# A change to a kernel

A Trainium2 kernel in raw Bass. Each change is traced through the code before it is run; then its result is given, and at the end why.

## The inputs

From the reference program:

~~~python
kernel_name = 'mk_adaln_ffn_d2_seqx_r4_24f8ba'
~~~

The reference program's inputs, by name, type and shape:

~~~text
x: float32 [64, 64, 1024]
itok_B_0_15: int32 [64]
itok_B_3_7: int32 [64]
L0_cond_weights: float32 [16, 64, 64]
L0_ffn_W_base: float32 [1024, 1024]
L0_ffn_b_base: float32 [1024]
L0_ffn_W_gate: float32 [8, 1024]
L0_ffn_A: float32 [8, 16, 1024]
L0_ffn_B: float32 [8, 1024, 16]
L1_cond_weight: float32 [8, 1024, 1024]
L1_ffn_A: float32 [8, 16, 1024]
L1_ffn_B: float32 [8, 1024, 16]
L1_ffn_Wr: float32 [8, 1024]
L1_ffn_br: float32 [8]
~~~

## The kernel

This version passes the check below. Parts that the changes do not touch are left out, as marked.

~~~python
from contextlib import ExitStack
import concourse.bass as bass
from concourse import mybir
F32 = mybir.dt.float32
F32R = mybir.dt.float32r
I32 = mybir.dt.int32
U32 = mybir.dt.uint32
ALU = mybir.AluOpType
ACT = mybir.ActivationFunctionType
AX = mybir.AxisListType
P = 128
SAMPLES = 64
CH = 64
D = 1024
KC = D // P
TOKENS = SAMPLES * CH
T = 512
ROUNDS = TOKENS // T
TILES = T // P
PER = T // CH
CONDS = 16
EXPERTS = 8
RANK = 16
HR = EXPERTS * RANK
HG = HR + EXPERTS
L1_SCALE = 16.0
UNITS = EXPERTS * KC
STAGE = KC
# ... lines 29 to 34 stand in the diff
            return ctx.enter_context(nc.sbuf_tensor(name, shape, dt))
        def ps(name):
            return ctx.enter_context(nc.psum_tensor(name, [P, T], F32))
        def sem(name):
            return ctx.enter_context(nc.semaphore(name))
        w_hi = sb("w_hi", [P, KC, D], F32R)
        with nc.sbuf_tensor("w_raw", [P, KC, D], F32) as w_raw:
            pass
        w_lo = sb("w_lo", [P, KC, D], F32R)
        with nc.sbuf_tensor("g_raw", [P, KC, 2, HG], F32) as g_raw:
            pass
        g_hl = sb("g_hl", [P, KC, 2, HG], F32R)
        b0_hi = sb("b0_hi", [P, D], F32R)
        with nc.sbuf_tensor("b0_raw", [P, D], F32) as b0_raw:
            pass
        b0_lo = sb("b0_lo", [P, D], F32R)
        b1_hi = sb("b1_hi", [P, D], F32R)
        with nc.sbuf_tensor("b1_raw", [P, D], F32) as b1_raw:
            pass
        b1_lo = sb("b1_lo", [P, D], F32R)
        yT = sb("yT", [P, 2, KC, T], F32R)
        x_rows = sb("x_rows", [P, TILES, D], F32)
        with nc.sbuf_tensor("stage", [P, STAGE, D], F32) as stage:
            pass
        xT = sb("xT", [P, 4, HALF, T], F32)
        with nc.sbuf_tensor("ag1_raw", [P, KC, HG], F32) as ag1_raw:
            pass
        x1T = sb("x1T", [P, 2, KC, 2, CH], F32R)
        adapter = sb("adapter", [P, SLOTS, KC, 2, HG], F32R)
        hwT = sb("hwT", [P, 2, T], F32R)
        lwT = sb("lwT", [P, 2, T], F32R)
        wc = sb("wc", [P, TILES, P], F32)
        identity = sb("identity", [P, P], F32)
        hg = sb("hg", [P, TILES, HG], F32)
        lg = sb("lg", [P, TILES, HG], F32)
        rows = sb("rows", [P, TILES, HR], F32)
        low_hi = sb("low_hi", [P, HG], F32)
        low_lo = sb("low_lo", [P, HG], F32)
        bias_cols = sb("bias_cols", [P, KC], F32)
        br_rows = sb("br_rows", [P, EXPERTS], F32)
# ... lines 75 to 83 left out
        top_d = sb("top_d", [P, TILES, 2], F32)
        top_exp = sb("top_exp", [P, TILES, 2], F32)
# ... lines 86 to 91 left out
        logits1 = sb("logits1", [P, TILES, EXPERTS], F32)
        max1 = sb("max1", [P, TILES], F32)
        below1 = sb("below1", [P, TILES, EXPERTS], F32)
        exp1 = sb("exp1", [P, TILES, EXPERTS], F32)
        sum1 = sb("sum1", [P, TILES], F32)
        inv1 = sb("inv1", [P, TILES], F32)
        inv16 = sb("inv16", [P, TILES], F32)
        score = sb("score", [P, TILES, EXPERTS], F32)
        scratch = x_rows[0:1, 0, :]
        EE = EXPERTS * EXPERTS
        asks = scratch[:, 0:EXPERTS * SAMPLES].rearrange("p (e s) -> p e s", e=EXPERTS)
        lower = scratch[:, 512:512 + EE].rearrange("p (e j) -> p e j", e=EXPERTS)
        pairs = scratch[:, 576:576 + EE].rearrange("p (j e) -> p j e", j=EXPERTS)
# ... lines 105 to 110 left out
        base_ps = [ps(f"base_ps{n}") for n in range(4)]
        mix_ps = [ps(f"mix_ps{n}") for n in range(2)]
        low_ps = ps("low_ps")
        out_ps = ps("out_ps")
        hg_banks = [mix_ps[0], mix_ps[1], low_ps, out_ps]
        low_banks = [low_ps, out_ps]
        ids_landed = sem("ids_landed")
        small_landed = sem("small_landed")
# ... lines 119 to 123 left out
        folded_stored = [sem(f"folded_stored{p}") for p in range(2)]
        plan_step = sem("plan_step")
        const_set = sem("const_set")
        expert_no_set = sem("expert_no_set")
# ... lines 128 to 133 stand in the diff
        wc_landed = sem("wc_landed")
        xT_landed = [sem(f"xT_landed{h}") for h in range(4)]
        stored = [sem(f"stored{h}") for h in range(4)]
        adapter_landed = [sem(f"adapter_landed{s}") for s in range(SLOTS)]
# ... lines 138 to 142 left out
        route_step = sem("route_step")
        top_exp_done = sem("top_exp_done")
        hwT_done = sem("hwT_done")
        hwT_hi_done = sem("hwT_hi_done")
        hwT_lo_done = sem("hwT_lo_done")
        main_done = sem("main_done")
        x1_done = sem("x1_done")
# ... lines 150 to 153 left out
        lg_done = sem("lg_done")
        score_step = sem("score_step")
        exp1_done = sem("exp1_done")
        lwT_done = sem("lwT_done")
        lwT_hi_done = sem("lwT_hi_done")
        lwT_lo_done = sem("lwT_lo_done")
        out_done = sem("out_done")
        final_done = sem("final_done")
# ... lines 162 to 169 stand in the diff
            return 2 * per * q + (per * r + n)
        def every_other(q, r, per):
            return per * q + (per * (r // 2) + per)
        def adapters_in_use(eng):
            eng.wait_ge(plan_step, PLAN_STEPS)
            return eng.value_load(plan[0:1, EXPERTS:EXPERTS + 1], min_val=2, max_val=EXPERTS)
        def adapter_at(eng, n):
            return eng.value_load(plan[0:1, bass.ds(n, 1)], min_val=0, max_val=EXPERTS - 1)
        def first_adapter(eng):
            eng.wait_ge(ids_landed, 16)
            return eng.value_load(ids[0:1, SAMPLES:SAMPLES + 1], min_val=0, max_val=EXPERTS - 1)
        def chunk(r, n):
            return xT[:, (2 * r + n // HALF) % 4, n % HALF, :]
# ... lines 183 to 186 left out
        def _(sp):
            def load_unit(e, c):
                sp.dma_start(stage[:, c, :], w1[bass.ds(KC * e + c, 1), :, :].rearrange("a p n -> (a p) n")
                             ).then_inc(unit_landed[c], 16)
            def load_x(q, r):
                for t in range(TILES):
                    sp.dma_start(x_rows[:, t, :], x[bass.ds(at(q, r, TILES, t), 1), :, :].rearrange("a p n -> (a p) n")
                                 ).then_inc(x_landed, 16)
            def load_wc(q, r):
                for i in range(PER):
                    no = sp.value_load(ids[0:1, bass.ds(at(q, r, PER, i), 1)], min_val=0, max_val=CONDS - 1)
                    half = slice((i % 2) * CH, (i % 2 + 1) * CH)
                    sp.dma_start(wc[half, i // 2, half], w_cond[bass.ds(no, 1), :, :].rearrange("a p n -> (a p) n")
                                 ).then_inc(wc_landed, 16)
            def load_w(k, half, many=1):
                cols = slice(half * T, (half + 1) * T)
                sp.dma_start(w_raw[:, k:k + many, cols], w0[:, k:k + many, cols]
                             ).then_inc(w_landed[k if half == 0 else KC + k // 2], 16)
            def load_xT(q, r, p):
                h = half_of(r, p)
# ... lines 207 to 218 stand in the diff
                    load_x(q, r + 1)
                    load_wc(q, r + 1)
                if l0:
                    load_xT(q, r, 0)
                    load_xT(q, r, 1)
                if l1:
                    for pair in range(4):
                        store_out(q, r - 1, pair)
            sp.dma_start(ids[:, SAMPLES:], adapter_ids).then_inc(ids_landed, 16)
            sp.dma_start(ag1_raw[:, :, :].rearrange("p k n -> p (k n)"), ag1).then_inc(ag1_landed, 16)
# ... lines 229 to 249 stand in the diff
            sp.dma_start(b1_raw[:, :], b1).then_inc(b_landed[1], 16)
            for p in range(2):
                sp.wait_ge(folded_stored[p], 16 * total)
            iteration(0, 0, l1=False)
            with sp.Fori(0, (ROUNDS - 2) // 2) as q:
# ... lines 255 to 263 stand in the diff
                pe.matmul(dst, st_hi, mv_lo, start=start, stop=False, skip_group_check=True)
                pe.matmul(dst, st_lo, mv_hi, start=False, stop=False, skip_group_check=True)
                return pe.matmul(dst, st_hi, mv_hi, start=False, stop=stop, skip_group_check=True)
            def fold(n):
                for c in range(KC):
                    pe.wait_ge(unit_landed[c], 16 * n + 16)
                    pe.wait_ge(unit_copied, KC * n + c + 1)
                    for oc in range(KC):
                        mm = pe.matmul(base_ps[c % BANKS][:, 0:HG], stage[:, c, oc * P:(oc + 1) * P],
                                       ag1_raw[:, oc, :], start=(oc == 0), stop=(oc == KC - 1))
                    mm.then_inc(unit_done, 1)
            def mix(q, r, k):
                if k == 0:
                    pe.wait_ge(x_landed, at(q, r, 16 * TILES, 16 * TILES))
                    pe.wait_ge(wc_landed, at(q, r, 16 * PER, 16 * PER))
                if k >= 2:
                    pe.wait_ge(yT_lo_done, at(q, r, KC, k - 1))
                for t in range(TILES):
                    mm = pe.matmul(mix_ps[k % 2][:, t * P:(t + 1) * P], x_rows[:, t, k * P:(k + 1) * P], wc[:, t, :],
                                   start=True, stop=True, skip_group_check=True)
                mm.then_inc(yT_done, 1)
            def gates(q, r):
                for t in range(TILES):
                    tile = slice(t * P, (t + 1) * P)
                    if t >= 2 and (r >= 1 or not isinstance(q, int)):
                        pe.wait_ge(final_done, at(q, r - 2, KC, 2 * KC - 1 + t - 2))
                    for k in range(KC):
                        if t == 0 and k in (0, KC - 1):
                            pe.wait_ge(yT_lo_done, at(q, r, KC, KC - 1 if k == 0 else KC))
                        pe.matmul(hg_banks[t][:, 0:2 * HG], yT[:, 0, k, tile], g_hl[:, k, :, :].rearrange("p h n -> p (h n)"),
                                  start=(k == 0), stop=False, skip_group_check=True)
# ... lines 295 to 321 stand in the diff
                                   start=(k == 0), stop=(k == KC - 1))
                mm.then_inc(low_done, 1)
            def turn_hw(q, r):
                pe.wait_ge(route_step, at(q, r, ROUTE_STEPS, ROUTE_STEPS))
# ... lines 326 to 353 stand in the diff
                        make_low(q, r - 1, k, low_banks)
                    if k == 5:
                        turn_hw(q, r)
# ... lines 357 to 385 stand in the diff
            pe.wait_ge(side_lo, SIDES)
# ... lines 387 to 401 stand in the diff
            act.dma_start(br_rows[:, :], br.partition_broadcast(P)).then_inc(small_landed, 16)
            act.dma_start(bias_cols[:, :], bias).then_inc(small_landed, 16)
            act.wait_ge(const_set, 5)
            act.activation(one_col[:, :], identity[:, 0:1], ACT.Exp)
            def take_unit(n, c, again):
                act.wait_ge(unit_done, KC * n + c + 1 + STAGE)
                if again:
                    act.wait_ge(folded_stored[c // HALF], 16 * n)
                if again or c >= 4:
                    act.wait_ge(folded_lo, KC * n + c - 3)
                act.copy(adapter[:, 0, c, 0, :], base_ps[c % BANKS][:, 0:HG])
                act.copy(hg[:, c % 4, :], base_ps[c % BANKS][:, 0:HG]).then_inc(unit_copied, 1)
            def take_adapter(n, e, again):
                for p in range(2):
                    half = slice(p * HALF, (p + 1) * HALF)
                    for c in range(p * HALF, (p + 1) * HALF):
                        take_unit(n, c, again)
                    act.wait_ge(folded_lo, KC * n + (p + 1) * HALF)
                    act.dma_start(folded[bass.ds(e, 1), :, half, :, :].rearrange("a p k h n -> (a p) k h n").bitcast(F32),
                                  adapter[:, 0, half, :, :].bitcast(F32)).then_inc(folded_stored[p], 16)
            def yT_high(q, r, k):
# ... lines 423 to 456 stand in the diff
            e = first_adapter(act)
            take_adapter(0, e, False)
            total = adapters_in_use(act)
            with act.Fori(1, total) as n:
                e = adapter_at(act, n)
                take_adapter(n, e, True)
            for k in range(KC):
                yT_high(0, 0, k)
            iteration(0, 0, l1=False)
            with act.Fori(0, (ROUNDS - 2) // 2) as q:
# ... lines 467 to 473 stand in the diff
                last = dve.memset(expert_no[:, e:e + 1], float(e))
            last.then_inc(expert_no_set, 1)
            dve.memset(max1[:, :], 0.0).then_inc(low_done, PER)
            dve.memset(inv16[:, :], 0.0).then_inc(final_done, KC)
            dve.memset(top_inv[:, :], 0.0).then_inc(unit_done, STAGE)
            dve.memset(inv1[:, :], 0.0).then_inc(unit_copied, BANKS)
            for h in range(4):
                dve.memset(sum1[:, h:h + 1], 0.0).then_inc(stored[h], 32)
# ... lines 482 to 484 left out
            over_e = [1, EXPERTS, EXPERTS]
            e_rows = expert_no[0:1, :].unsqueeze(2).to_broadcast(over_e)
            e_cols = expert_no[0:1, :].unsqueeze(1).to_broadcast(over_e)
# ... lines 488 to 490 left out
            plan_after(dve.tensor_tensor(asks[:, :, :], ids_f[:, :].unsqueeze(1).to_broadcast([1, EXPERTS, SAMPLES]),
                                         expert_no[0:1, :].unsqueeze(2).to_broadcast([1, EXPERTS, SAMPLES]),
                                         ALU.is_equal), 2)
            plan_after(dve.reduce_max(used[:, :], asks[:, :, :], AX.X), 3)
            plan_after(dve.tensor_scalar(not_first[:, :], expert_no[0:1, :], ids_f[:, 0:1], None,
                                         ALU.not_equal), 4)
            plan_after(dve.tensor_tensor(used[:, :], used[:, :], not_first[:, :], ALU.mult), 5)
            plan_after(dve.tensor_tensor(lower[:, :, :], e_cols, e_rows, ALU.is_le), 6)
            plan_after(dve.tensor_tensor(lower[:, :, :], lower[:, :, :],
                                         used[:, :].unsqueeze(1).to_broadcast(over_e), ALU.mult), 7)
            plan_after(dve.reduce_sum(used_before[:, :], lower[:, :, :], AX.X), 8)
            plan_after(dve.tensor_tensor(used_no[:, :], used[:, :], expert_no[0:1, :], ALU.mult), 9)
# ... lines 503 to 510 left out
            def split(hi, lo, raw, landed, n):
                dve.wait_ge(landed, 16)
                dve.tensor_copy(hi, raw).then_inc(side_hi, 1)
                dve.wait_ge(side_hi, n + 1)
                dve.tensor_tensor(lo, raw, hi, ALU.subtract).then_inc(side_lo, 1)
# ... lines 516 to 523 left out
            def x1T_low(q, r, i):
                for p in range(2):
                    dve.wait_ge(x1T_hi_done, at(q, r, 2 * PER, 2 * i + p + 1))
                    half = slice(p * HALF, (p + 1) * HALF)
                    dve.tensor_tensor(x1T[:, i % 2, half, 1, :], xT[:, half_of(r, p), :, i * CH:(i + 1) * CH],
                                      x1T[:, i % 2, half, 0, :], ALU.subtract).then_inc(x1T_lo_done, 1)
            def routing(q, r):
                def after(n):
                    dve.wait_ge(route_step, at(q, r, ROUTE_STEPS, n))
                def step(instruction):
                    instruction.then_inc(route_step, 1)
                over = [P, TILES, EXPERTS]
                dve.wait_ge(hg_copied, at(q, r, TILES, TILES))
                step(dve.reduce_max(max0[:, :], hg[:, :, HR:HG], AX.X))
                for t in range(TILES):
                    step(dve.max(top8[:, t, :], hg[:, t, HR:HG]))
                after(5)
                step(dve.tensor_tensor(top_d[:, :, :], top8[:, :, 0:2],
                                       max0[:, :].unsqueeze(2).to_broadcast([P, TILES, 2]), ALU.subtract))
                for t in range(TILES):
                    step(dve.max_index(top_at[:, t, :], top8[:, t, :], hg[:, t, HR:HG]))
# ... lines 545 to 547 left out
                step(dve.tensor_tensor(route_a[:, :, :], expert_no[:, :].unsqueeze(1).to_broadcast(over),
                                       top_no[:, :, 0:1].to_broadcast(over), ALU.is_equal))
                step(dve.tensor_tensor(route_b[:, :, :], expert_no[:, :].unsqueeze(1).to_broadcast(over),
                                       top_no[:, :, 1:2].to_broadcast(over), ALU.is_equal))
                dve.wait_ge(top_exp_done, at(q, r, 1, 1))
                step(dve.reduce_sum(top_sum[:, :], top_exp[:, :, :], AX.X))
                after(14)
                step(dve.reciprocal(top_inv[:, :], top_sum[:, :]))
                after(15)
                step(dve.tensor_tensor(top_w[:, :, :], top_exp[:, :, :],
                                       top_inv[:, :].unsqueeze(2).to_broadcast([P, TILES, 2]), ALU.mult))
                after(16)
                step(dve.tensor_tensor(route_a[:, :, :], route_a[:, :, :], top_w[:, :, 0:1].to_broadcast(over), ALU.mult))
                step(dve.tensor_tensor(route_b[:, :, :], route_b[:, :, :], top_w[:, :, 1:2].to_broadcast(over), ALU.mult))
                after(18)
                step(dve.tensor_tensor(route[:, :, :], route_a[:, :, :], route_b[:, :, :], ALU.add))
                after(19)
                step(dve.tensor_tensor(rows[:, :, :].rearrange("p t (e k) -> p t e k", k=RANK),
# ... lines 566 to 573 stand in the diff
                    half = slice(part * CH, (part + 1) * CH)
                    dve.reduce_sum(name[mine, :], bank[half, 0:2 * HG].rearrange("p (h n) -> p n h", h=2), AX.X
                                   ).then_inc(halves_summed, 1)
                dve.wait_ge(halves_summed, at(q, r, 2 * PER, 2 * i + 2))
# ... lines 578 to 625 stand in the diff
                copy_hg(q, r, 1)
                if l1:
                    x1T_low(q, r - 1, 1)
                copy_hg(q, r, 2)
                copy_hg(q, r, 3)
                routing(q, r)
                if l1:
                    for i in range(2, PER):
                        x1T_low(q, r - 1, i)
                        sum_low(q, r - 1, i - 2)
                hwT_low(q, r)
                if l1:
                    sum_low(q, r - 1, PER - 2)
# ... lines 639 to 645 stand in the diff
                    yT_low(q, r + 1, 0)
                    yT_low(q, r + 1, 1)
                if l1:
                    lwT_low(q, r - 1)
                for k in range(2, KC):
# ... lines 651 to 668 stand in the diff
                      HALF1 + k // 2)
            split(b1_hi[:, :], b1_lo[:, :], b1_raw[:, :], b_landed[1], SIDES - 1)
            dve.wait_ge(const_set, 5)
            dve.wait_ge(small_landed, 48)
            iteration(0, 0, l1=False)
# ... lines 674 to 692 stand in the diff
            pool.memset(wc[:, :, :], 0.0).then_inc(const_set, 2)
            pool.wait_ge(const_set, 3)
            pool.affine_select(out=identity[:, :], in_=identity[:, :], compare_op=ALU.not_equal, fill=1.0,
                               base=0, pattern=[[-1, P]], channel_multiplier=1).then_inc(const_set, 2)
            def low_of_adapter(n):
                for c in range(KC):
                    pool.wait_ge(unit_copied, KC * n + c + 1 + BANKS)
                    pool.tensor_tensor(adapter[:, 0, c, 1, :], hg[:, c % 4, :], adapter[:, 0, c, 0, :], ALU.subtract
# ... lines 701 to 705 left out
            def load_adapter(q, r, i):
                e = pool.value_load(ids[0:1, bass.ds(at(q, r, PER, SAMPLES + i), 1)], min_val=0, max_val=EXPERTS - 1)
                if i >= SLOTS:
                    pool.wait_ge(low_done, at(q, r, PER, PER + i - SLOTS + 1))
                elif r >= 1 or not isinstance(q, int):
                    pool.wait_ge(low_done, at(q, r - 1, PER, PER + (7, 8, 6)[i]))
                pool.dma_start(adapter[:, i % SLOTS, :, :, :], folded[bass.ds(e, 1), :, :, :, :].rearrange("a p k h n -> (a p) k h n")
                             ).then_inc(adapter_landed[i % SLOTS], 16)
            def iteration(q, r, l0=True, l1=True):
                if l1:
                    for i in range(SLOTS, PER):
                        load_adapter(q, r - 1, i)
# ... lines 718 to 723 stand in the diff
            iteration(0, 0, l1=False)
            with pool.Fori(0, (ROUNDS - 2) // 2) as q:
                for r in (1, 2):
                    iteration(q, r)
            iteration(0, ROUNDS - 1)
            iteration(0, ROUNDS, l0=False)
def unpack(got):
    got = got.reshape(ROUNDS, KC // 2, P, 2, T).transpose(0, 4, 1, 3, 2)
    return got.reshape(SAMPLES, CH, D)
def kernel(**inputs):
# ... lines 734 to 740 left out
    g0 = np.concatenate([get("L0_ffn_A").reshape(HR, D), get("L0_ffn_W_gate")], axis=0)
    ag1 = np.concatenate([get("L1_ffn_A").reshape(HR, D), get("L1_ffn_Wr")], axis=0)
    w1 = get("L1_cond_weight").reshape(EXPERTS, KC, P, KC, P).transpose(0, 3, 2, 1, 4).reshape(UNITS, P, D)
    x_turned = get("x").reshape(ROUNDS, T, 2, HALF, P).transpose(0, 2, 4, 3, 1).reshape(2 * ROUNDS, P, HALF, T)
    arrays = {
# ... lines 746 to 750 left out
        "w0": chunked(get("L0_ffn_W_base").T, D).reshape(P, KC, D),
# ... lines 752 to 771 left out
~~~

## The check

Each version is built for the chip and then run in the instruction-level simulator with its race detector on. The run must end, and the outputs must be finite and agree with the reference within bounds. A version can fail by a data race, a semaphore race, a deadlock, NaN or inf, wrong values, a read of memory that it has not written, or a refusal by the build. The simulator fills memory that was never written with NaN and refuses most reads of bytes that still belong to an earlier tile.

## Change 1, to the kernel above

~~~diff
--- before.py
+++ after.py
@@ -29,6 +29,9 @@
 BANKS = 4
 SLOTS = 3
 HALF = KC // 2
+WARM = 24
+A, B = slice(0, T // 2), slice(T // 2, T)
+ALL = slice(0, T)
 def build(nc, x, x_turned, cond_ids, adapter_ids, w_cond, w0, g0, bias, b0, w1, ag1, b1, br, folded, out):
     with ExitStack() as ctx:
         def sb(name, shape, dt):
@@ -128,6 +131,8 @@
         g_landed = sem("g_landed")
         w_landed = [sem(f"w_landed{n}") for n in range(KC + 4)]
         b_landed = [sem(f"b_landed{n}") for n in range(2)]
+        g_split_hi = sem("g_split_hi")
+        g_split = sem("g_split")
         side_hi = sem("side_hi")
         side_lo = sem("side_lo")
         x_landed = sem("x_landed")
@@ -162,8 +167,8 @@
         PLAN_STEPS = 14
         ROUTE_STEPS = 20
         SCORE_STEPS = 8
-        SIDES = 1 + KC + 1 + 4 + 1
-        HALF0 = 1 + KC
+        SIDES = KC + 1 + 4 + 1
+        HALF0 = KC
         B0_SPLIT = HALF0 + 1
         HALF1 = B0_SPLIT
         def at(q, r, per, n=0):
@@ -207,12 +212,12 @@
                 sp.wait_ge(stored[h], every_other(q, r, 32))
                 sp.dma_start(xT[:, h, :, :], x_turned[bass.ds(at(q, r, 2, p), 1), :, :, :].rearrange("a p k n -> (a p) k n")
                              ).then_inc(xT_landed[h], 16)
-            def store_out(q, r, pair):
+            def store_out(q, r, pair, toks=ALL):
                 h = half_of(r, pair // 2)
-                sp.wait_ge(final_done, at(q, r, KC, KC + 2 * pair + 2))
+                sp.wait_ge(final_done, at(q, r + (toks == B), KC, KC + 2 * pair + 2))
                 two = slice(2 * (pair % 2), 2 * (pair % 2) + 2)
-                sp.dma_start(out[bass.ds(at(q, r, 4, pair), 1), :, :, :].rearrange("a p k n -> (a p) k n"), xT[:, h, two, :]
-                             ).then_inc(stored[h], 16)
+                sp.dma_start(out[bass.ds(at(q, r, 4, pair), 1), :, :, toks].rearrange("a p k n -> (a p) k n"),
+                             xT[:, h, two, toks]).then_inc(stored[h], 16)
             def iteration(q, r, l0=True, l1=True, ahead=True):
                 if ahead:
                     sp.wait_ge(yT_done, at(q, r + 1, KC))
@@ -229,21 +234,19 @@
             e = first_adapter(sp)
             for c in range(KC):
                 load_unit(e, c)
+            sp.wait_ge(const_set, 5)
+            sp.wait_ge(small_landed, 48)
+            load_wc(0, 0)
             total = adapters_in_use(sp)
-            load_x(0, 0)
-            sp.dma_start(g_raw[:, :, 1, :], g0).then_inc(g_landed, 16)
-            for k in range(HALF):
-                load_w(k, 0)
             with sp.Fori(1, total) as n:
                 e = adapter_at(sp, n)
                 for c in range(KC):
                     sp.wait_ge(unit_done, KC * n + c + 1)
                     load_unit(e, c)
-            for k in range(HALF, KC):
+            load_x(0, 0)
+            sp.dma_start(g_raw[:, :, 1, :], g0).then_inc(g_landed, 16)
+            for k in range(KC):
                 load_w(k, 0)
-            sp.wait_ge(const_set, 5)
-            sp.wait_ge(small_landed, 48)
-            load_wc(0, 0)
             sp.dma_start(b0_raw[:, :], b0).then_inc(b_landed[0], 16)
             for k in range(0, KC, 2):
                 load_w(k, 1, 2)
@@ -255,9 +258,11 @@
                 for r in (1, 2):
                     iteration(q, r)
             iteration(0, ROUNDS - 1, ahead=False)
-            iteration(0, ROUNDS, l0=False, ahead=False)
+            for toks in (A, B):
+                for pair in range(4):
+                    store_out(0, ROUNDS - 1, pair, toks)
             for h in range(4):
-                sp.wait_ge(stored[h], 32 * ROUNDS // 2 + 32)
+                sp.wait_ge(stored[h], 32 * ROUNDS // 2 + 32 + (32 if h >= 2 else 0))
         @block.tensor
         def _(pe):
             def product(dst, st_hi, st_lo, mv_hi, mv_lo, start, stop):
@@ -295,27 +300,31 @@
                         mm = pe.matmul(hg_banks[t][:, 0:HG], yT[:, 1, k, tile], g_hl[:, k, 0, :],
                                        start=False, stop=(k == KC - 1), skip_group_check=True)
                     mm.then_inc(hg_done, 1)
-            def base(q, r, half, k):
+            def base(q, r, half, k, toks=ALL):
+                bank = ALL if toks == ALL else (A, B)[half]
                 for n in range(4):
                     if k == 0:
-                        if half == 1:
+                        if toks == B:
+                            pe.wait_ge(x1_done, at(q, r, KC, HALF * half + n + 1))
+                        elif half == 1 and toks == ALL:
                             pe.wait_ge(x1_done, at(q, r, KC, n + 1))
-                        elif r >= 1 or not isinstance(q, int):
+                        elif half == 0 and (r >= 1 or not isinstance(q, int)):
                             pe.wait_ge(x1_done, at(q, r - 1, KC, HALF + n + 1))
                     cols = slice((HALF * half + n) * P, (HALF * half + n + 1) * P)
-                    product(base_ps[n][:, :], w_hi[:, k, cols], w_lo[:, k, cols], yT[:, 0, k, :], yT[:, 1, k, :],
-                            k == 0, False)
-            def delta(half):
+                    product(base_ps[n][:, bank], w_hi[:, k, cols], w_lo[:, k, cols], yT[:, 0, k, toks],
+                            yT[:, 1, k, toks], k == 0, False)
+            def delta(half, toks=ALL):
+                bank = ALL if toks == ALL else (A, B)[half]
                 for n in range(4):
                     cols = slice((HALF * half + n) * P, (HALF * half + n + 1) * P)
-                    product(base_ps[n][:, :], b0_hi[:, cols], b0_lo[:, cols], hwT[:, 0, :], hwT[:, 1, :], False, True
-                            ).then_inc(main_done, 1)
+                    product(base_ps[n][:, bank], b0_hi[:, cols], b0_lo[:, cols], hwT[:, 0, toks], hwT[:, 1, toks],
+                            False, True).then_inc(main_done, 1)
             def make_low(q, r, i, banks):
                 pe.wait_ge(adapter_landed[i % SLOTS], 16 * at(q, r, (3, 3, 2)[i % SLOTS], i // SLOTS + 1))
                 pe.wait_ge(x1T_lo_done, at(q, r, 2 * PER, 2 * i + 2))
-                if i >= len(banks):
-                    pe.wait_ge(lg_done, at(q, r, PER, i - len(banks) + 1))
-                bank = banks[i % len(banks)]
+                if i >= 2:
+                    pe.wait_ge(lg_done, at(q, r, PER, i - 1))
+                bank = banks[i % 2]
                 for k in range(KC):
                     mm = pe.matmul(bank[:, 0:2 * HG], x1T[:, i % 2, k, :, :].rearrange("p h n -> p (h n)"),
                                    adapter[:, i % SLOTS, k, :, :].rearrange("p h n -> p (h n)"),
@@ -326,28 +335,28 @@
                 for t in range(TILES):
                     mm = pe.transpose(mix_ps[0][:, t * P:(t + 1) * P], rows[:, t, :], identity[:, :])
                 mm.then_inc(hwT_done, 1)
-            def turn_lw(q, r):
+            def turn_lw(q, r, tiles=range(TILES)):
                 pe.wait_ge(score_step, at(q, r, SCORE_STEPS, SCORE_STEPS))
-                for t in range(TILES):
+                for t in tiles:
                     mm = pe.transpose(low_ps[:, t * P:(t + 1) * P], rows[:, t, :], identity[:, :])
                 mm.then_inc(lwT_done, 1)
-            def make_out(q, r, n, bank, free):
+            def make_out(q, r, n, bank, free, toks=ALL):
                 if n == 0:
                     pe.wait_ge(lwT_lo_done, at(q, r, 1, 1))
                 if free:
                     pe.wait_ge(final_done, at(q, r, KC, KC + free))
                 cols = slice(n * P, (n + 1) * P)
-                product(bank[:, :], b1_hi[:, cols], b1_lo[:, cols], lwT[:, 0, :], lwT[:, 1, :], True, True
+                product(bank, b1_hi[:, cols], b1_lo[:, cols], lwT[:, 0, toks], lwT[:, 1, toks], True, True
                         ).then_inc(out_done, 1)
-            def iteration(q, r, l1=True, ahead=True):
+            def iteration(q, r, l1=True, ahead=True, toks=ALL):
                 first = isinstance(q, int) and r == 0
                 if first:
-                    pe.wait_ge(side_lo, 1)
+                    pe.wait_ge(g_split, 1)
                 gates(q, r)
                 for k in range(KC):
                     if first:
-                        pe.wait_ge(side_lo, 2 + k)
-                    base(q, r, 0, k)
+                        pe.wait_ge(side_lo, 1 + k)
+                    base(q, r, 0, k, toks)
                     if l1:
                         if k < 2:
                             pe.wait_ge(hg_copied, at(q, r, TILES, TILES))
@@ -357,29 +366,31 @@
                 pe.wait_ge(hwT_lo_done, at(q, r, 1, 1))
                 if first:
                     pe.wait_ge(side_lo, B0_SPLIT)
-                delta(0)
+                delta(0, toks)
                 for k in range(KC):
                     if first:
                         pe.wait_ge(side_lo, HALF1 + k // 2 + 1)
-                    base(q, r, 1, k)
+                    base(q, r, 1, k, toks)
                     if ahead:
                         mix(q, r + 1, k)
                     if l1 and k == 1:
                         turn_lw(q, r - 1)
                     if l1 and k >= 2:
-                        make_out(q, r - 1, k - 2, out_ps, k - 2)
-                if l1:
-                    make_out(q, r - 1, KC - 2, low_ps, 0)
-                delta(1)
-                if l1:
-                    make_out(q, r - 1, KC - 1, out_ps, KC - 2)
+                        make_out(q, r - 1, k - 2, out_ps[:, :], k - 2)
+                if l1:
+                    make_out(q, r - 1, KC - 2, low_ps[:, :], 0)
+                delta(1, toks)
+                if l1:
+                    make_out(q, r - 1, KC - 1, out_ps[:, :], KC - 2)
+            pe.wait_ge(const_set, 5)
+            for _ in range(WARM):
+                pe.transpose(mix_ps[0][:, 0:P], identity[:, :], identity[:, :])
             pe.wait_ge(ag1_landed, 16)
             fold(0)
             total = adapters_in_use(pe)
             with pe.Fori(1, total) as n:
                 fold(n)
             pe.wait_ge(unit_copied, KC * total + BANKS)
-            pe.wait_ge(const_set, 5)
             for k in range(KC):
                 mix(0, 0, k)
             iteration(0, 0, l1=False)
@@ -387,15 +398,27 @@
             with pe.Fori(0, (ROUNDS - 2) // 2) as q:
                 for r in (1, 2):
                     iteration(q, r)
-            iteration(0, ROUNDS - 1, ahead=False)
-            for i in range(PER):
-                if i == 0:
-                    pe.wait_ge(final_done, KC * ROUNDS)
-                make_low(0, ROUNDS - 1, i, low_banks)
-            turn_lw(0, ROUNDS - 1)
-            pe.wait_ge(x1_done, KC * ROUNDS)
+            last = ROUNDS - 1
+            iteration(0, last, ahead=False, toks=A)
+            for k in range(KC):
+                base(0, last, 0, k, B)
+                if 2 <= k < 2 + HALF:
+                    if k < 4:
+                        pe.wait_ge(final_done, KC * ROUNDS - 1 + k - 2)
+                    make_low(0, last, k - 2, low_banks)
+            delta(0, B)
+            for k in range(KC):
+                base(0, last, 1, k, B)
+                if k == 1:
+                    turn_lw(0, last, range(TILES // 2))
+                for n in ((), (), (0,), (1, 2), (3, 4), (5, 6), (7,), ())[k]:
+                    make_out(0, last, n, (out_ps, low_ps)[n % 2][:, A], max(n - 1, 0), A)
+            delta(1, B)
+            for i in range(HALF, PER):
+                make_low(0, last, i, mix_ps)
+            turn_lw(0, ROUNDS, range(TILES // 2, TILES))
             for n in range(KC):
-                make_out(0, ROUNDS - 1, n, base_ps[n % 4], max(n - 3, 0))
+                make_out(0, ROUNDS, n, base_ps[n % 4][:, A], max(n - 3, 0), B)
         @block.scalar
         def _(act):
             act.dma_start(ids[:, 0:SAMPLES], cond_ids).then_inc(small_landed, 16)
@@ -423,34 +446,37 @@
                 act.wait_ge(yT_done, at(q, r, KC, k + 1))
                 act.copy(yT[:, 0, k, :], mix_ps[k % 2][:, :]).then_inc(yT_hi_done, 1)
             def x1T_high(q, r, i):
-                if i == 0:
-                    act.wait_ge(x1_done, at(q, r, KC, KC))
+                last = isinstance(q, int) and r == ROUNDS - 1
+                if i == 0 or i == HALF and last:
+                    act.wait_ge(x1_done, at(q, r + (i == HALF), KC, KC))
                 act.wait_ge(low_done, at(q, r, PER, PER + i - 1))
                 for p in range(2):
                     act.copy(x1T[:, i % 2, p * HALF:(p + 1) * HALF, 0, :], xT[:, half_of(r, p), :, i * CH:(i + 1) * CH]
                              ).then_inc(x1T_hi_done, 1)
-            def iteration(q, r, l0=True, l1=True, ahead=True):
+            def score_exp(q, r, tiles=slice(0, TILES)):
+                act.wait_ge(score_step, at(q, r, SCORE_STEPS, 3))
+                act.activation(exp1[:, tiles, :], below1[:, tiles, :], ACT.Exp).then_inc(exp1_done, 1)
+            def lwT_high(q, r, toks=ALL):
+                act.wait_ge(lwT_done, at(q, r, 1, 1))
+                act.copy(lwT[:, 0, toks], low_ps[:, toks]).then_inc(lwT_hi_done, 1)
+            def iteration(q, r, l1=True, ahead=True):
                 if l1:
                     x1T_high(q, r - 1, 0)
                     x1T_high(q, r - 1, 1)
-                if l0:
-                    act.wait_ge(route_step, at(q, r, ROUTE_STEPS, 6))
-                    act.activation(top_exp[:, :, :], top_d[:, :, :], ACT.Exp).then_inc(top_exp_done, 1)
+                act.wait_ge(route_step, at(q, r, ROUTE_STEPS, 6))
+                act.activation(top_exp[:, :, :], top_d[:, :, :], ACT.Exp).then_inc(top_exp_done, 1)
                 if l1:
                     for i in range(2, PER):
                         x1T_high(q, r - 1, i)
-                if l0:
-                    act.wait_ge(hwT_done, at(q, r, 1, 1))
-                    act.copy(hwT[:, 0, :], mix_ps[0][:, :]).then_inc(hwT_hi_done, 1)
-                if l1:
-                    act.wait_ge(score_step, at(q, r - 1, SCORE_STEPS, 3))
-                    act.activation(exp1[:, :, :], below1[:, :, :], ACT.Exp).then_inc(exp1_done, 1)
+                act.wait_ge(hwT_done, at(q, r, 1, 1))
+                act.copy(hwT[:, 0, :], mix_ps[0][:, :]).then_inc(hwT_hi_done, 1)
+                if l1:
+                    score_exp(q, r - 1)
                 if ahead:
                     yT_high(q, r + 1, 0)
                     yT_high(q, r + 1, 1)
                 if l1:
-                    act.wait_ge(lwT_done, at(q, r - 1, 1, 1))
-                    act.copy(lwT[:, 0, :], low_ps[:, :]).then_inc(lwT_hi_done, 1)
+                    lwT_high(q, r - 1)
                 if ahead:
                     for k in range(2, KC):
                         yT_high(q, r + 1, k)
@@ -467,7 +493,11 @@
                 for r in (1, 2):
                     iteration(q, r)
             iteration(0, ROUNDS - 1, ahead=False)
-            iteration(0, ROUNDS, l0=False, ahead=False)
+            for p in range(2):
+                for i in range(p * HALF, (p + 1) * HALF):
+                    x1T_high(0, ROUNDS - 1, i)
+                score_exp(0, ROUNDS - 1 + p, slice(2 * p, 2 * p + 2))
+                lwT_high(0, ROUNDS - 1 + p, (A, B)[p])
         @block.vector
         def _(dve):
             for e in range(EXPERTS):
@@ -566,8 +596,8 @@
                                        hg[:, :, 0:HR].rearrange("p t (e k) -> p t e k", k=RANK),
                                        route[:, :, :].unsqueeze(3).to_broadcast([P, TILES, EXPERTS, RANK]),
                                        ALU.mult))
-            def sum_low(q, r, i):
-                bank = low_banks[i % 2]
+            def sum_low(q, r, i, banks=low_banks):
+                bank = banks[i % 2]
                 mine = slice((i % 2) * CH, (i % 2 + 1) * CH)
                 dve.wait_ge(low_done, at(q, r, PER, PER + i + 1))
                 for part, name in enumerate((low_hi, low_lo)):
@@ -578,48 +608,54 @@
                 dve.tensor_tensor(lg[mine, i // 2, :], low_hi[mine, :], low_lo[mine, :], ALU.add).then_inc(lg_done, 1)
             def score_after(q, r, n):
                 dve.wait_ge(score_step, at(q, r, SCORE_STEPS, n))
-            def score_logits(q, r):
-                over = [P, TILES, EXPERTS]
-                dve.wait_ge(lg_done, at(q, r, PER, PER))
-                dve.tensor_tensor(logits1[:, :, :], lg[:, :, HR:HG], br_rows[:, :].unsqueeze(1).to_broadcast(over), ALU.add
-                                  ).then_inc(score_step, 1)
+            def score_logits(q, r, t0=0, t1=TILES):
+                tiles = slice(t0, t1)
+                over = [P, t1 - t0, EXPERTS]
+                dve.wait_ge(lg_done, at(q, r - (t0 > 0), PER, t1 * PER // TILES))
+                dve.tensor_tensor(logits1[:, tiles, :], lg[:, tiles, HR:HG],
+                                  br_rows[:, :].unsqueeze(1).to_broadcast(over), ALU.add).then_inc(score_step, 1)
                 score_after(q, r, 1)
-                dve.reduce_max(max1[:, :], logits1[:, :, :], AX.X).then_inc(score_step, 1)
+                dve.reduce_max(max1[:, tiles], logits1[:, tiles, :], AX.X).then_inc(score_step, 1)
                 score_after(q, r, 2)
-                dve.tensor_tensor(below1[:, :, :], logits1[:, :, :], max1[:, :].unsqueeze(2).to_broadcast(over),
-                                  ALU.subtract).then_inc(score_step, 1)
-            def scoring(q, r):
-                over = [P, TILES, EXPERTS]
+                dve.tensor_tensor(below1[:, tiles, :], logits1[:, tiles, :],
+                                  max1[:, tiles].unsqueeze(2).to_broadcast(over), ALU.subtract).then_inc(score_step, 1)
+            def scoring(q, r, t0=0, t1=TILES):
+                tiles = slice(t0, t1)
+                over = [P, t1 - t0, EXPERTS]
                 dve.wait_ge(exp1_done, at(q, r, 1, 1))
-                dve.reduce_sum(sum1[:, :], exp1[:, :, :], AX.X).then_inc(score_step, 1)
+                dve.reduce_sum(sum1[:, tiles], exp1[:, tiles, :], AX.X).then_inc(score_step, 1)
                 score_after(q, r, 4)
-                dve.reciprocal(inv1[:, :], sum1[:, :]).then_inc(score_step, 1)
+                dve.reciprocal(inv1[:, tiles], sum1[:, tiles]).then_inc(score_step, 1)
                 score_after(q, r, 5)
-                dve.tensor_scalar(inv16[:, :], inv1[:, :], L1_SCALE, None, ALU.mult).then_inc(score_step, 1)
+                dve.tensor_scalar(inv16[:, tiles], inv1[:, tiles], L1_SCALE, None, ALU.mult).then_inc(score_step, 1)
                 score_after(q, r, 6)
-                dve.tensor_tensor(score[:, :, :], exp1[:, :, :], inv16[:, :].unsqueeze(2).to_broadcast(over), ALU.mult
-                                  ).then_inc(score_step, 1)
+                dve.tensor_tensor(score[:, tiles, :], exp1[:, tiles, :], inv16[:, tiles].unsqueeze(2).to_broadcast(over),
+                                  ALU.mult).then_inc(score_step, 1)
                 score_after(q, r, 7)
-                dve.tensor_tensor(rows[:, :, :].rearrange("p t (e k) -> p t e k", k=RANK),
-                                  lg[:, :, 0:HR].rearrange("p t (e k) -> p t e k", k=RANK),
-                                  score[:, :, :].unsqueeze(3).to_broadcast([P, TILES, EXPERTS, RANK]),
+                dve.tensor_tensor(rows[:, tiles, :].rearrange("p t (e k) -> p t e k", k=RANK),
+                                  lg[:, tiles, 0:HR].rearrange("p t (e k) -> p t e k", k=RANK),
+                                  score[:, tiles, :].unsqueeze(3).to_broadcast([P, t1 - t0, EXPERTS, RANK]),
                                   ALU.mult).then_inc(score_step, 1)
             def hwT_low(q, r):
                 dve.wait_ge(hwT_hi_done, at(q, r, 1, 1))
                 dve.tensor_tensor(hwT[:, 1, :], mix_ps[0][:, :], hwT[:, 0, :], ALU.subtract).then_inc(hwT_lo_done, 1)
-            def lwT_low(q, r):
+            def lwT_low(q, r, toks=ALL):
                 dve.wait_ge(lwT_hi_done, at(q, r, 1, 1))
-                dve.tensor_tensor(lwT[:, 1, :], low_ps[:, :], lwT[:, 0, :], ALU.subtract).then_inc(lwT_lo_done, 1)
-            def add_base(q, r, n):
+                dve.tensor_tensor(lwT[:, 1, toks], low_ps[:, toks], lwT[:, 0, toks], ALU.subtract
+                                  ).then_inc(lwT_lo_done, 1)
+            def add_base(q, r, n, toks=ALL):
+                bank = ALL if toks == ALL else (A, B)[n // HALF]
+                row = chunk(r, n)[:, toks]
                 if n % HALF == 0:
                     dve.wait_ge(xT_landed[half_of(r, n // HALF)], every_other(q, r, 16))
-                dve.wait_ge(main_done, at(q, r, KC, n + 1))
-                dve.scalar_tensor_tensor(chunk(r, n), base_ps[n % HALF][:, :], bias_cols[:, n:n + 1], chunk(r, n),
+                dve.wait_ge(main_done, at(q, r + (toks == B), KC, n + 1))
+                dve.scalar_tensor_tensor(row, base_ps[n % HALF][:, bank], bias_cols[:, n:n + 1], row,
                                          ALU.add, ALU.add).then_inc(x1_done, 1)
-            def final(q, r, n, bank):
-                dve.wait_ge(out_done, at(q, r, KC, n + 1))
-                dve.tensor_tensor(chunk(r, n), chunk(r, n), bank[:, :], ALU.add).then_inc(final_done, 1)
-            def iteration(q, r, l1=True, ahead=True):
+            def final(q, r, n, bank, toks=ALL):
+                row = chunk(r, n)[:, toks]
+                dve.wait_ge(out_done, at(q, r + (toks == B), KC, n + 1))
+                dve.tensor_tensor(row, row, bank, ALU.add).then_inc(final_done, 1)
+            def iteration(q, r, l1=True, ahead=True, toks=ALL):
                 copy_hg(q, r, 0)
                 if l1:
                     x1T_low(q, r - 1, 0)
@@ -639,7 +675,7 @@
                     sum_low(q, r - 1, PER - 1)
                     score_logits(q, r - 1)
                 for n in range(HALF):
-                    add_base(q, r, n)
+                    add_base(q, r, n, toks)
                 if l1:
                     scoring(q, r - 1)
                 if ahead:
@@ -651,18 +687,17 @@
                     if ahead:
                         yT_low(q, r + 1, k)
                     if l1:
-                        final(q, r - 1, k - 2, out_ps)
-                if l1:
-                    final(q, r - 1, KC - 2, low_ps)
+                        final(q, r - 1, k - 2, out_ps[:, :])
+                if l1:
+                    final(q, r - 1, KC - 2, low_ps[:, :])
                 for n in range(HALF, KC):
-                    add_base(q, r, n)
-                if l1:
-                    final(q, r - 1, KC - 1, out_ps)
-            split(g_hl[:, :, 0, :], g_hl[:, :, 1, :], g_raw[:, :, 1, :], g_landed, 0)
-            for k in range(KC):
-                split(w_hi[:, k, 0:T], w_lo[:, k, 0:T], w_raw[:, k, 0:T], w_landed[k], 1 + k)
+                    add_base(q, r, n, toks)
+                if l1:
+                    final(q, r - 1, KC - 1, out_ps[:, :])
             for k in range(KC):
                 yT_low(0, 0, k)
+            for k in range(KC):
+                split(w_hi[:, k, 0:T], w_lo[:, k, 0:T], w_raw[:, k, 0:T], w_landed[k], k)
             split(b0_hi[:, :], b0_lo[:, :], b0_raw[:, :], b_landed[0], HALF0)
             for k in range(0, KC, 2):
                 split(w_hi[:, k:k + 2, T:D], w_lo[:, k:k + 2, T:D], w_raw[:, k:k + 2, T:D], w_landed[KC + k // 2],
@@ -674,19 +709,35 @@
             with dve.Fori(0, (ROUNDS - 2) // 2) as q:
                 for r in (1, 2):
                     iteration(q, r)
-            iteration(0, ROUNDS - 1, ahead=False)
-            x1T_low(0, ROUNDS - 1, 0)
-            x1T_low(0, ROUNDS - 1, 1)
-            for i in range(2, PER):
-                x1T_low(0, ROUNDS - 1, i)
-                sum_low(0, ROUNDS - 1, i - 2)
-            sum_low(0, ROUNDS - 1, PER - 2)
-            sum_low(0, ROUNDS - 1, PER - 1)
-            score_logits(0, ROUNDS - 1)
-            scoring(0, ROUNDS - 1)
-            lwT_low(0, ROUNDS - 1)
+            last = ROUNDS - 1
+            iteration(0, last, ahead=False, toks=A)
+            x1T_low(0, last, 0)
+            x1T_low(0, last, 1)
+            x1T_low(0, last, 2)
+            sum_low(0, last, 0)
+            x1T_low(0, last, 3)
+            for i in range(1, HALF):
+                sum_low(0, last, i)
+            score_logits(0, last, 0, TILES // 2)
+            for n in range(HALF):
+                add_base(0, last, n, B)
+            scoring(0, last, 0, TILES // 2)
+            lwT_low(0, last, A)
             for n in range(KC):
-                final(0, ROUNDS - 1, n, base_ps[n % 4])
+                final(0, last, n, (out_ps, low_ps)[n % 2][:, A], A)
+            for n in range(HALF, KC):
+                add_base(0, last, n, B)
+            for i in range(HALF, PER):
+                x1T_low(0, last, i)
+                if i >= HALF + 2:
+                    sum_low(0, last, i - 2, mix_ps)
+            sum_low(0, last, PER - 2, mix_ps)
+            sum_low(0, last, PER - 1, mix_ps)
+            score_logits(0, ROUNDS, TILES // 2, TILES)
+            scoring(0, ROUNDS, TILES // 2, TILES)
+            lwT_low(0, ROUNDS, B)
+            for n in range(KC):
+                final(0, last, n, base_ps[n % 4][:, A], B)
         @block.gpsimd
         def _(pool):
             pool.memset(identity[:, :], 0.0).then_inc(const_set, 1)
@@ -718,6 +769,10 @@
                 if l0:
                     for i in range(SLOTS):
                         load_adapter(q, r, i)
+            pool.wait_ge(g_landed, 16)
+            pool.tensor_copy(g_hl[:, :, 0, :], g_raw[:, :, 1, :]).then_inc(g_split_hi, 1)
+            pool.wait_ge(g_split_hi, 1)
+            pool.tensor_tensor(g_hl[:, :, 1, :], g_raw[:, :, 1, :], g_hl[:, :, 0, :], ALU.subtract).then_inc(g_split, 1)
             for p in range(2):
                 pool.wait_ge(folded_stored[p], 16 * total)
             pool.tensor_tensor(wait_col[:, :], identity[:, 0:1], identity[:, 0:1], ALU.add)
~~~

### Trace

**1. The hunks, in order.**
- Constants: `WARM = 24`, token halves `A`, `B`, `ALL`.
- New semaphores `g_split_hi`, `g_split`.
- `SIDES` 15→14, `HALF0` 9→8; `B0_SPLIT` and `HALF1` become 9.
- SP `store_out` takes `toks`; its `final_done` target shifts a round for B.
- SP prologue: `load_wc(0, 0)` moves ahead of the plan; `load_x`, `g_raw` and `load_w(0..3)` move after the Fori.
- SP tail: eight half stores; `stored[2..3]` targets +32.
- PE `base`/`delta`: `toks` and a half-bank column slice of `base_ps[n]`; `make_low` waits on `i >= 2`.
- PE `turn_lw`, `make_out`, `iteration`: `tiles`/`toks`, `g_split` wait, `side_lo` 1+k; 24 warm transposes into `mix_ps[0]`.
- PE tail: last round split into A and B; `mix_ps` used as low banks.
- ACT: `x1T_high` extra wait, `score_exp`, `lwT_high`, new tail.
- DVE: tile and token slices, g split removed, `yT_low(0, 0, k)` ahead of the splits, new tail.
- Pool: g split added.

**2. Split counts.** DVE splits are w k (n=0..7), b0 (n=8), four w halves (9..12) and b1 (13 = `SIDES - 1`). That makes 14 increments. PE waits 1+k, then 9, then 10..13, then 14, which all agree.

**3. SP prologue.** `wc` is memset by Pool under `const_set`, and `ids` lands under `small_landed` 48. Both waits precede `load_wc`. `x_rows[0:1, 0, :]` is the plan scratch, and `load_x` still follows `adapters_in_use(sp)`. `mix(0, 0, k)` needs `yT_lo_done` from DVE, which now runs `yT_low` first and needs no split. No cycle forms.

**4. Pool g split.** All operands are SBUF, which is legal for GpSimd. An F32R output from Pool already appears in `low_of_adapter`. Whether `tensor_copy` casts to F32R on Pool the Trainium skill does not say. The subtract waits `g_split_hi` 1, and `gates` waits `g_split` 1. Lines 701 to 705 are left out. `g_raw` lands after SP's Fori, which needs only `unit_done`, so Pool's wait can be met.

**5. Warm transposes.** They read `identity` after `const_set` 5 and write `mix_ps[0][:, 0:P]`. The next access to that bank is PE's own `mix`, and the Trainium skill, "PSUM — Partial Sum Buffer", states that matmuls complete in program order.

**6. Stores.** Chunk slots are `(2r + p) % 4`, so round 7 uses h = 2, 3.
- h=2 receives rounds 1, 3 and 5 (96), round 7's four half stores (64) and the preset 32. The total is 192, equal to 128+32+32.
- A pair waits `final_done` 56+8+2p+2 = 66..72. B waits 74..80. The finals run preset 8, round 6 to 64, A 65..72, B 73..80, which matches.

**7. Score counts in the tail.**
- `score_step` reaches 56 after round 6. A gives 57..64 and B (r=8) gives 65..72.
- `score_logits` B waits `lg_done` `at(0, 7, 8, 8)` = 64; A waits 60.
- `turn_lw(0, ROUNDS)` waits 72. `make_out(0, 8, 0)` waits `lwT_lo_done` 9.
- `x1T_high(…, 4)` waits `x1_done` 72, the last B `add_base`.
- No deadlock appears in the order ACT x1T 0..3, PE `make_low` 0..3 at k=2..5, DVE `sum_low`.

**8. Accumulation bits in the half banks.** The groups in `base_ps[n]` run in sequence: half 0 in columns A is closed by `delta(0, A)` before half 1 starts in columns B. A later `start` clears only the bits of a finished group, so values are unaffected.

**9. Round 7, pass A: does half 1 wait for the reader of half 0?** The main counts are `main_done` 57..60 from `delta(0, A)`, and `x1_done` 57..60 from `add_base` n=0..3.
- DVE: `dve.wait_ge(main_done, at(q, r + (toks == B), KC, n + 1))` is 57 for n=0. It then reads `base_ps[0][:, A]`, columns 0..255.
- PE: the next call is `base(q, r, 1, 0, toks)` with toks A, half 1. `toks == B` is false, `half == 1 and toks == ALL` is false, and `half == 0` is false. No wait is issued.
- `first` is false and `ahead` is false, so no `mix` wait intervenes either.
- PE writes `base_ps[0][:, B]`, columns 256..511. `ps` allots `[P, 512]` fp32, exactly one 2 KiB bank on all four quadrants.
- PE's next waits are `score_step` 56 at k=1 (`turn_lw`), after k=0 and k=1 have written all four banks. DVE issues `scoring(q, r - 1)` after the four `add_base`, so that wait orders only k≥2.
- For k=0 and k=1, TensorE writes and VectorE reads of the same bank are unordered.
- The Trainium skill, "PSUM — Partial Sum Buffer", states that two engines on one bank and quadrant collide even at disjoint columns, and that guards go by bank, not by address.
- The removed wait `x1_done` n+1 was what ordered this. The bytes are disjoint, but the bank conflict has no ordering line on any schedule.

**10. Pass B repeats the pattern.**
- `base(0, last, 0, 0, B)` waits `x1_done` 57+n only, then writes columns A of `base_ps[n]`. DVE's `add_base` n=4..7 of pass A reads columns B of those banks after `main_done` 61..64. The first ordering wait is `final_done` 63 at k=2, which DVE increments before those reads, so it does not cover them.
- `base(…, 1, 0, B)` waits 61+n and writes columns B, while `add_base(0, last, n, B)` n=0..3 reads columns A after `main_done` 65..68. This is unordered again.

**11. `low_ps` in the tail.**
- `make_low` 0 waits `final_done` 63, the round-6 final of n=6 on `low_ps`. `make_low` 1 waits 64 for `out_ps`. Both close.
- `turn_lw` A waits `score_step` 64, after `sum_low` 3.
- `make_out` n=1 writes `low_ps[:, A]` after n=0 has waited `lwT_lo_done` 8.
- n≥2 waits `final_done` 64+n−1, the final of n−2 on the same bank.
- `turn_lw` B follows score 72, which comes after all A finals on DVE.

**12. `mix_ps` as low banks.** `make_low` 4 waits `x1T_lo_done` 122, which DVE issues after `hwT_low` of round 7. i=6 waits `lg_done` 61, from `sum_low` 4. The final `make_out` into `base_ps[n % 4][:, A]` follows score 72, hence all `add_base`. These banks are ordered.

**13. Weighing.** The counts, the prologue and the low banks close. The build risk in step 4 is possible but unsupported by any stated rule. The missing order in step 9 is structural: TensorE writes `base_ps[0][:, B]` while VectorE may read `base_ps[0][:, A]`, and step 10 adds two more cases. A detector that judged bytes alone would let it pass, but the check names bank conflicts among races. The forecast is a data race at round 7, half 1, k=0.

Verdict before the run: it fails with a data race (chance of passing: 33 in 100).

### Result

The version failed with a data race.

~~~text
PsumBankConflict: PSUM bank conflict (core 0): DVE READ(base_ps0) and the earlier PE WRITE(base_ps0) both use PSUM bank 0, partitions 0-31, and nothing orders them: the earlier instruction is PE instruction #3395 and engine DVE is only synchronized with PE instructions through #3371.
Prior Instruction I-3033 :  PE Matmult out=[dt.float32@base_ps0_set+256:[[512, 128], [1, 256]]] in=[dt.float32r@yT_set+512:[[8192, 128], [1, 256]], dt.float32r@w_hi_set+1536:[[8192, 128], [1, 128]]] start_tensor_calc=False stop_tensor_calc=False tile_size=(128, 128) tile_position=(0, 0) 
Current Instruction I-4870 : DVE TensorScalarPtr wait:S[main_done]>=57 out=[dt.float32@xT_set+4096:[[8192, 128], [1, 256]]] in=[dt.float32@base_ps0_set:[[512, 128], [1, 256]], dt.float32@bias_cols_set:[[8, 128], [1, 1]], dt.float32@xT_set+4096:[[8192, 128], [1, 256]]] op0=AluOpType.add reverse0=False op1=AluOpType.add reverse1=False apply_transpose=False is_tensor_scalar_addr=False is_scalar_tensor_tensor=True is_tensor_tensor_scan=False negate_second_output=False  update:S[x1_done]++1
~~~

## Trying a fix

Step 9 found this fault: DVE waits `main_done` 57 and reads `base_ps0` columns 0..255, unordered against PE #3395, a round 7 `w_hi` matmul writing at +256. Waits must go by bank: `x1_done` 57..60 there and, for step 10's two cases, 61..64 and 65..68.

~~~diff
--- before.py
+++ after.py
@@ -306,6 +306,6 @@
                     if k == 0:
                         if toks == B:
-                            pe.wait_ge(x1_done, at(q, r, KC, HALF * half + n + 1))
-                        elif half == 1 and toks == ALL:
+                            pe.wait_ge(x1_done, at(q, r, KC, HALF * (half + 1) + n + 1))
+                        elif half == 1:
                             pe.wait_ge(x1_done, at(q, r, KC, n + 1))
                         elif half == 0 and (r >= 1 or not isinstance(q, int)):
~~~

Each switch of half or pass now waits for the `add_base` that read the same bank last. The risk is a deadlock. DVE reaches the B `add_base` calls only after `sum_low` 0..3, but PE issues `make_low` 0..3 and `delta(0, B)` before it waits for 65, so no cycle forms. The readers of 61..64 need only `delta(1, A)` and earlier outputs. A second fault in the new tail or the moved g split remains possible, though the counts agree. Chance of passing: 86 in 100.

The patched version passed the check.

The pass confirms that the waits order these writes and reads without a deadlock; the patched version was not run on a chip. The patch cures the fault. It gives up the overlap of `base` with the `add_base` reads of the same bank, so the separate column halves now buy none; the token split and the tail stay. Neither changed line was run alone, so pass B's wait is unproven by itself.

## Why change 1 failed

The Trainium skill, "PSUM — Partial Sum Buffer", gives the rule: two engines must be ordered per bank and quadrant, even at disjoint columns. Before the change, `if half == 1:` waited on `x1_done` n+1 and gave that order. Moving everything to columns A would order nothing by itself. By the same page a chip is harmed when the accesses overlap in time, with a collision error and wrong reads (not run).

The trace in hindsight. Step 9 decided it, with the right bank and the right missing wait.

Step 13 is off in one index: "half 1, k=0". The message names the k=1 write, the second of the two trips that step 9 listed as unordered. Step 13 is also wrong that "the check names bank conflicts among races": the check as printed names a data race and a semaphore race, and it is the message that shows bank conflicts are counted.

Step 10's two further conflicts follow from the code, though no run showed them alone. The patched version orders both. Step 10 omitted that `make_low`'s `x1T_lo_done` 114 wait at k=2 orders the later writes, so only k=0..2 were exposed in pass B, half 0.

Step 4's doubt about the Pool `tensor_copy` is settled for the build, since this version built and ran, and the patched version passed with it. Steps 4 and 6 leaned on left-out lines: lines 701 to 705 of the Pool program and the definition of `half_of`.

To carry over. When a change splits a PSUM tensor into column ranges so that one of TensorE, VectorE and ScalarE can use one range while another of them uses the other, check whether both ranges lie in one 2 KiB bank on a common quadrant. If they do, the two accesses must still be ordered, by the old wait or by another that gives the same order.
